# A change to a kernel

A Trainium2 kernel in raw Bass. Each change is traced through the code before it is run; then its result is given, and at the end why.

## The inputs

From the reference program:

~~~python
kernel_name = 'mk_conv_attn_hybrid_d4_conv_nhwc768_r4_7e69f8'
~~~

The reference program's inputs, by name, type and shape:

~~~text
x: float32 [8, 16, 16, 192]
L0_conv_qkv_w: float32 [192, 576]
L0_conv_qkv_b: float32 [576]
L0_conv_proj_w: float32 [192, 192]
L0_conv_proj_b: float32 [192]
L0_conv_rel_pos_h: float32 [27, 16]
L0_conv_rel_pos_w: float32 [27, 16]
L0_conv_norm1_w: float32 [192]
L0_conv_norm1_b: float32 [192]
L0_conv_norm2_w: float32 [192]
L0_conv_norm2_b: float32 [192]
L0_conv_fc1_w: float32 [192, 768]
L0_conv_fc1_b: float32 [768]
L0_conv_fc2_w: float32 [768, 192]
L0_conv_fc2_b: float32 [192]
L1_conv_w_qkv: float32 [192, 576]
L1_conv_b_qkv: float32 [576]
L1_conv_w_proj: float32 [192, 192]
L1_conv_b_proj: float32 [192]
L1_conv_rel_pos_h: float32 [63, 16]
L1_conv_rel_pos_w: float32 [63, 16]
L2_attn_W_kqv: float32 [192, 576]
L2_attn_b_kqv: float32 [576]
L2_attn_W_proj: float32 [192, 192]
L2_attn_b_proj: float32 [192]
L2_ffn_router_w: float32 [8, 192]
L2_ffn_w1: float32 [8, 512, 192]
L2_ffn_w2: float32 [8, 192, 512]
L3_attn_w_qkv: float32 [192, 576]
L3_attn_w_out: float32 [192, 192]
L3_attn_b_out: float32 [192]
L3_ffn_w_router: float32 [4, 192]
L3_ffn_gamma1: float32 [192]
L3_ffn_beta1: float32 [192]
L3_ffn_w1: float32 [1344, 192]
L3_ffn_b1: float32 [1344]
L3_ffn_w2: float32 [384, 960]
L3_ffn_b2: float32 [384]
~~~

## The kernel

This version passes the check below. Parts that the changes do not touch are left out, as marked.

~~~python
from contextlib import ExitStack
import numpy as np
import concourse.bass as bass
from concourse import mybir
F32 = mybir.dt.float32
BF16 = mybir.dt.bfloat16
ALU = mybir.AluOpType
ACT = mybir.ActivationFunctionType
AX = mybir.AxisListType
B, HH, WW, D = 8, 16, 16, 192
NTOK = HH * WW
HEADS, HD = 12, 16
QUADS, QH = 3, 4
IMGS = 2
TURNS = B // IMGS
T = IMGS * NTOK
TT = T // 128
CH = 96
WS = 14
# ... lines 20 to 23 left out
BLOCK = NPAD // 2
EB = 2 * WS
MLP = 4 * D
NM = MLP // 128
E2, I2 = 8, 512
EARLY = 5
E3 = 4
CAP = NTOK // 2
SEGS = [(0, 24), (24, 48), (48, 96), (96, 192)]
MASKED = -1e30
VW = 2 * HD
WL = 2 * QUADS * 128 + D
class Attn:
    def __init__(self, name, scale, rel=0, pad=False, causal=False):
        self.name, self.scale, self.rel, self.pad, self.causal = name, scale, rel, pad, causal
        kinds = ("pads", "full") if pad else ("full",)
        self.units = [(kind, 2 * s + k) for s in range(QUADS) for kind in kinds for k in range(2)]
        self.per = 2 * len(kinds)
        self.lag = 5 if pad else 3
L0 = Attn("l0", HD ** -0.5, rel=WS, pad=True)
L1 = Attn("l1", HD ** -0.5, rel=HH)
L2 = Attn("l2", HD ** -0.5, causal=True)
L3 = Attn("l3", D ** -0.5)
L4 = Attn("l4", HD ** -0.5)
# ... lines 48 to 58 stand in the diff
WITH_B2_HIDDEN = "SchShTShcWhScTScSVTScSVScV"
WITH_B2_NEXT = "ScnSnTSncWnScTScSVTScSVScV"
class Signals:
    def __init__(self, nc, ctx, loop, names, per):
        self.sem = {n: ctx.enter_context(nc.semaphore(f"{loop}_{n}")) for n in names}
        self.per = {n: per.get(n, 1) for n in names}
        self.made = dict.fromkeys(names, 0)
class Port:
    def __init__(self, signals):
        self.s = signals
        self.seen = dict.fromkeys(signals.sem, 0)
        self.base = dict(self.seen)
        self.stage(0, 0)
        self.starting = True
    def stage(self, turn, coming=None, rounds=0, looping=False):
        self.turn, self.coming, self.rounds, self.looping = turn, coming, rounds, looping
        self.starting = False
        self.seen["dve_step"] = 0
    def next(self, name, n=1):
        self.seen[name] += n
        return self.s.sem[name], self.rounds * self.s.per[name] + self.seen[name]
    def passed(self, name, n):
        self.seen[name] += n
    def mark(self):
        self.base = dict(self.seen)
    def behind(self, name, n):
        return self.base[name] + n > self.seen[name]
# ... lines 86 to 96 left out
NAMES = ["dve_step", "var_ready", "rstd_ready", "gvar_ready", "grstd_ready", "rows_ready", "turned", "xt_ready",
         "xt0_ready", "xt1_ready", "q01_mm", "q2k0_mm", "k12_mm", "v_mm", "q01_ready", "q2k0_ready", "k12_ready",
         "v_ready", "rel_mm", "rel_ready", "strips_ready", "packed", "n_var", "n_rstd", "n_rows", "n_turned", "n_xt0",
         "n_xt1", "sc_mm", "max_done", "neg_mm", "shift_done", "st_mm", "exp_done", "pv_mm", "at_ready", "back_mm",
         "div_done", "proj_mm", "fc1_mm", "h_ready", "fc2_mm", "stat_ready", "stat_mm", "gate_mm", "gate_in",
         "gate_exp", "turn_end", "waited"]
NAMES_B = ["dve_step", "pool_step", "var_ready", "rstd_ready", "rows_ready", "y_normed", "y_ready", "xg_ready", "turned", "xt_ready",
           "q01_mm", "q2k0_mm", "k12_mm", "v_mm", "q01_ready", "q2k0_ready", "k12_ready", "v_ready",
           "n_var", "n_rstd", "n_rows", "n_turned", "n_xt", "n_q01_mm", "n_q2k0_mm", "n_k12_mm", "n_v_mm", "n_q01_ready",
           "n_q2k0_ready", "n_k12_ready", "n_v_ready", "sc_mm", "max_done", "neg_mm", "shift_done", "st_mm", "exp_done",
           "pv_mm", "at_ready", "back_mm", "div_done", "proj_mm", "ffn2_mm", "fc1_mm", "h_ready", "gate_mm", "gate_in",
           "gate_exp", "choice_in", "choice_mm", "side_free", "turn_end", "waited"]
def play(plan, attend, **sides):
    at = dict.fromkeys("STVW", 0)
    for piece in plan:
# ... lines 112 to 114 left out
        elif sides[piece] is not None:
            next(sides[piece], None)
def start_a(q, run, jobs):
# ... lines 118 to 120 left out
    run(q, L0, 0, START_A, n=first(q, 1))
def round_a(q, run, jobs, more):
    first, a1, a2, a3 = jobs
    run(q, L0, 1, WITH_A1_L0, c=a1(q, 0))
    run(q, L1, 0, WITH_A1_L1, c=a1(q, 1))
    run(q, L1, 1, WITH_A2, c=a2(q, 0))
    run(q, L2, 0, WITH_A2, c=a2(q, 1))
    run(q, L2, 1, WITH_A3_L2, c=a3(q, 0), n=first(q, 0) if more else None)
    if more:
        run(q, L0, 0, WITH_A3_L0, c=a3(q, 1), n=first(q, 1))
# ... lines 131 to 135 left out
    for im in range(IMGS):
# ... lines 137 to 152 left out
def by_window(z, packed):
# ... lines 154 to 156 left out
    for hs, ws, at in parts:
        n = (hs.stop - hs.start) * (ws.stop - ws.start)
        if len(z.shape) == 2:
            out.append((z.rearrange("p (h w) -> p h w", h=HH)[:, hs, ws],
                        packed[:, at:at + n].rearrange("p (h w) -> p h w", h=hs.stop - hs.start)))
        else:
            out.append((z.rearrange("p s (h w) -> p s h w", h=HH)[:, :, hs, ws],
                        packed[:, :, at:at + n].rearrange("p s (h w) -> p s h w", h=hs.stop - hs.start)))
    return out
def program(nc, a, out, per):
    with ExitStack() as ctx:
# ... lines 168 to 176 left out
        xt = sb("xt", CH + 1, 2, T)
# ... lines 178 to 210 left out
        ties = sb("ties", 128, 2, NTOK)
# ... lines 212 to 223 left out
        hid2 = zone[:, 0:8 * T].rearrange("p (m t) -> p m t", m=8)
# ... lines 225 to 241 left out
        rw = sb("rw", 128, 2 * E2 * I2)
        n0, n1 = 2 * WS * 128, 2 * HH * 128
        relw = {"l0": rw[:, 0:n0].rearrange("p (a h n) -> p a h n", a=2, h=WS),
                "l1": rw[:, n0:n0 + n1].rearrange("p (a h n) -> p a h n", a=2, h=HH)}
        es = {"l0": rw[:, n0 + n1:n0 + n1 + NTOK], "l1": rw[:, n0 + n1 + NTOK:n0 + n1 + 2 * NTOK]}
        epad = sb("epad", 128, NPAD)
        moe1 = rw[0:CH, :].rearrange("p (c e i) -> p c e i", c=2, e=E2)
# ... lines 249 to 251 left out
        ffn1 = rw[0:CH + 1, 0:n2].rearrange("p (c n) -> p c n", c=2)
        ffn2 = rw[:, n2:n3].rearrange("p (m f n) -> p m f n", m=NM, f=2)
        ffn2a = rw[0:CH + 1, n3:n3 + 4 * D].rearrange("p (c f n) -> p c f n", c=2, f=2)
        cols = sb("cols", CH + 1, 2, 4)
        gb3 = sb("gb3", 128, 2, D)
        ident = sb("ident", 128, 128)
# ... lines 258 to 263 left out
        ps = ctx.enter_context(nc.psum_tensor("ps", [128, 8, 512], F32))
        ld_x, ld_x_rest, ld_qkv, ld_rel, ld_rest, ld_b, ld_moe, ld_late, ld_ffn = (
            sem(n) for n in ("ld_x", "ld_x_rest", "ld_qkv", "ld_rel", "ld_rest", "ld_b", "ld_moe", "ld_late",
                          "ld_ffn"))
# ... lines 268 to 271 left out
        sm = Signals(nc, ctx, "m", ["dve_step", "var_ready", "rstd_ready", "rows_ready", "turned", "xt0_ready",
# ... lines 273 to 275 left out
        loads_qkv = [(ident[:, :], a["ident"]), (cols[:, :, :], a["cols"]), (one16[:, :], a["one16"]), (wts["l0"], a["lw0"])]
        loads_rel = [(rw[:, 0:n0], a["relw0"]), (winrow[:, :], a["winrow"]), (es["l0"], a["es0"]), (epad[:, :], a["epad"]),
                     (kpad, a["kpad"]), (vpad[:, :, :], a["vpad"]), (tri[:, :], a["tri"])]
        loads_rest = [(fc1[:, :, :], a["fc1"]), (fc2[:, :, :], a["fc2"]), (fc2b[:, :], a["fc2b"]),
                      (ggrp[:, :], a["ggrp"]), (wts["l1"], a["lw1"]), (rw[:, n0:n0 + n1], a["relw1"]),
                      (es["l1"], a["es1"]), (wts["l2"], a["lw2"]), (rout[:, :, :], a["rout"]),
                      (wp[:, :, :, :], a["wp"])]
        loads_b = [(lw2[:, :, :, :], a["lwb"]), (gb3[:, :, :], a["gb3"]), (ties[:, :, :], a["ties"])]
# ... lines 284 to 293 left out
            for dst, src in loads_qkv:
                sp.dma_start(dst, src).then_inc(ld_qkv, 16)
            for dst, src in loads_rel:
                sp.dma_start(dst, src).then_inc(ld_rel, 16)
            for dst, src in loads_rest:
                sp.dma_start(dst, src).then_inc(ld_rest, 16)
            sp.dma_start(xall[:, TT:, :], tokens[:, TT:, :]).then_inc(ld_x_rest, 16)
            for dst, src in loads_b:
                sp.dma_start(dst, src).then_inc(ld_b, 16)
            sp.wait_ge(sa.sem["proj_mm"], (TURNS - 1) * 3 * IMGS + 2 * IMGS)
            sp.dma_start(moe1, a["moe1"]).then_inc(ld_moe, 16)
            sp.dma_start(moe2[:, 0:EARLY], a["moe2"][:, 0:EARLY]).then_inc(ld_moe, 16)
            sp.wait_ge(sa.sem["proj_mm"], TURNS * 3 * IMGS)
            sp.dma_start(moe2[:, EARLY:], a["moe2"][:, EARLY:]).then_inc(ld_late, 16)
            sp.wait_ge(sm.sem["turn_end"], TURNS)
            for dst, src in loads_ffn:
                sp.dma_start(dst, src).then_inc(ld_ffn, 16)
            with sp.Fori(0, TURNS) as t:
                sp.wait_ge(sbb.sem["turn_end"], (t + 1) * IMGS)
                sp.dma_start(out.rearrange("(t p) d -> p t d", p=128)[:, bass.ds(t * TT, TT), :],
                             turn_x(t)).then_inc(stored, 16)
            sp.wait_ge(stored, 16 * TURNS)
        @block.tensor
# ... lines 317 to 325 stand in the diff
                    for j in range(2):
                        r0 = 32 * (2 * (i % 2) + j)
                        r, rr = slice(r0, r0 + 32), slice(r0, r0 + 32)
                        if kind == "pads":
                            o = ps[:, j, 0:NPAD]
                            if at == 0:
                                last = mm(o, qb[r, im, s, 128:NTOK], kpad[r, s, :], True, False)
                            else:
                                last = mm(o, relt[rr, im, s, 128:NTOK], epad[rr, :], False, True)
                            continue
                        half = at // 2 if l.rel else at
                        hs = slice(half * 128, half * 128 + 128)
                        o = ps[:, j, half * NTOK:(half + 1) * NTOK]
                        if l.causal:
                            last = pe.matmul(ps[:, j, half * 128:half * 256 + 128], qb[r, im, s, hs],
                                             kb[r, im, s, 0:128 + 128 * half], start=False, stop=True,
                                             skip_group_check=True)
                        elif l.rel and at % 2:
                            last = mm(o, relt[rr, im, s, hs], es[l.name][rr, :], False, True)
                        else:
                            last = mm(o, qb[r, im, s, hs], kb[r, im, s, :], True, not l.rel)
                    return last
                def second_scores(unit, at):
                    kind, i = unit
                    s = i // 2
                    for j in range(2):
# ... lines 352 to 354 left out
                        if kind == "pads":
                            ks = slice(half * BLOCK, (half + 1) * BLOCK)
                            o = ps[0:BLOCK, 2 + j, half * EDGE:(half + 1) * EDGE]
                            if at % 2 == 0:
                                last = mm(o, kpad[r, s, ks], qm[r, s, INNER:], True, False)
                            else:
                                last = mm(o, epad[rr, ks], relt[rr, im, s, INNER:], False, True)
# ... lines 362 to 367 left out
                        elif l.rel and at % 2:
                            last = mm(o, es[l.name][rr, hs], relt[rr, im, s, :], False, True)
                        else:
                            last = mm(o, kb[r, im, s, hs], qm[r, s, :], True, not l.rel)
                    return last
                def masks(front, back):
                    wide = [128, 2, 128]
                    for j in range(2):
                        if front is not None:
                            pe.matmul(ps[:, j, :].rearrange("p (f k) -> p f k", f=2)[:, :, 0:128], ident16[:, :],
                                      tri16[:, :].unsqueeze(1).to_broadcast(wide), start=True, stop=False,
                                      skip_group_check=True)
                        if back is not None:
                            pe.matmul(ps[:, 2 + j, :].rearrange("p (f k) -> p f k", f=2)[:, :, 0:128], tri16[:, :],
                                      ident16[:, :].unsqueeze(1).to_broadcast(wide), start=True, stop=False,
                                      skip_group_check=True)
                def scores(k):
# ... lines 385 to 387 left out
                    if front and k and q.behind("max_done", k):
                        pe.wait_ge(*q.to("max_done", k))
                    if back:
                        if q.behind("shift_done", b // l.per + 1):
                            pe.wait_ge(*q.to("shift_done", b // l.per + 1))
                        if b and q.behind("exp_done", b):
                            pe.wait_ge(*q.to("exp_done", b))
# ... lines 395 to 403 left out
                        if at < parts2:
                            last = second_scores(back, at)
                            if at == parts2 - 1:
                                last.then_inc(*q.adds("st_mm"))
                def shift(s):
                    if q.behind("max_done", l.per * (s + 1)):
                        pe.wait_ge(*q.to("max_done", l.per * (s + 1)))
                    for half in range(2):
                        last = pe.transpose(ps[:, 5, half * 128:half * 128 + 128], neg[:, s % 2, half, :], ident[:, :])
                    last.then_inc(*q.adds("neg_mm"))
                def values(s):
                    if q.behind("exp_done", l.per * (s + 1)):
                        pe.wait_ge(*q.to("exp_done", l.per * (s + 1)))
                    bank, t0 = (4, s * NTOK) if s < 2 else (5, NTOK)
                    for k in range(2):
                        c0 = 128 * k if l.causal else 0
                        for j in range(QH):
                            last = mm(ps[32 * j:32 * j + 32, bank, t0 + c0:t0 + NTOK], vb[:, im, k, s * QH + j, :],
                                      pk[:, (2 * s + j // 2) % 4, j % 2, k, 0:NTOK - c0], k == 0, k == 1)
                        if l.pad and k == 0:
                            for block in range(2):
                                for j in range(QH):
                                    mm(ps[32 * j:32 * j + 32, bank, t0 + INNER:t0 + NTOK], vpad[:, s * QH + j, :],
# ... lines 427 to 437 stand in the diff
                            if l.rel:
                                pe.wait_ge(*q.next("strips_ready"))
                            if l.pad:
                                pe.wait_ge(*q.next("packed"))
                                pe.wait_ge(const_ready, 1)
                            q.mark()
                        scores(k)
                    elif kind == "T":
                        shift(k)
                    elif kind == "W":
# ... lines 448 to 453 stand in the diff
                return piece
            def run(q, l, im, plan, **sides):
                play(plan, paired(q, l, im), **sides)
            def flip(q, z, im):
                for c in range(2):
                    for i in range(2):
                        last = pe.transpose(ps[0:CH + 1, 6 + c, i * 128:(i + 1) * 128],
                                            z[:, 2 * im + i, c * CH:c * CH + CH + 1], ident[:, :])
                last.then_inc(*q.adds("turned"))
            def quad_b(l, xi, s, bank, at):
                for c in range(2):
                    last = mm(ps[:, bank, at:at + NTOK], wts[l.name][:, c, s * 128:(s + 1) * 128], xi[:, c, :],
                              c == 0, c == 1)
                return last
            def value_rows(l, xi, bank):
                for i in range(2):
                    for c in range(2):
                        last = mm(ps[:, bank, i * D:(i + 1) * D], xi[:, c, i * 128:(i + 1) * 128],
                                  wts[l.name][:, c, 768:768 + D], c == 0, c == 1)
                return last
            def qkv_a(q, l, im):
                xi = xt[:, :, im * NTOK:(im + 1) * NTOK]
                xk = xp if l.pad else xi
                quad_b(l, xi, 0, 6, 0)
                quad_b(l, xi, 1, 6, NTOK).then_inc(*q.adds("q01_mm"))
                yield
                quad_b(l, xi, 2, 7, 0)
                quad_b(l, xk, 3, 7, NTOK).then_inc(*q.adds("q2k0_mm"))
                yield
                pe.wait_ge(*q.next("q01_ready"))
                quad_b(l, xk, 4, 6, 0)
                quad_b(l, xk, 5, 6, NTOK).then_inc(*q.adds("k12_mm"))
                yield
                pe.wait_ge(*q.next("q2k0_ready"))
                value_rows(l, xk, 7).then_inc(*q.adds("v_mm"))
                yield
                if l.rel:
                    rwt = relw[l.name]
                    if l.pad:
                        pe.wait_ge(ld_rel, 16 * len(loads_rel))
# ... lines 494 to 499 stand in the diff
                            last = pe.matmul(o[:, :, k, :], rwt[:, 0, at % l.rel, :], qi[:, :, at, :],
                                             start=k == 0, stop=True, skip_group_check=True)
                        last.then_inc(*q.adds("rel_mm"))
# ... lines 503 to 508 stand in the diff
                            last = pe.matmul(o[:, :, :, k], rwt[:, 1, at % l.rel, :], qi[:, :, :, at],
                                             start=k == 0, stop=True, skip_group_check=True)
                        last.then_inc(*q.adds("rel_mm"))
                        yield
            def first_a(q, im):
                yield
                yield
                pe.wait_ge(*q.next("n_rows"))
                rows_in = 2 * (1 - im)
                for c in range(2):
                    for i in range(2):
                        last = pe.transpose(ps[0:CH + 1, 6 + c, i * 128:(i + 1) * 128],
                                            xn[:, rows_in + i, c * CH:c * CH + CH + 1], ident[:, :])
                last.then_inc(*q.adds("n_turned"))
                yield
                pe.wait_ge(*q.next("n_xt0"))
                pe.wait_ge(*q.next("n_xt1"))
                yield from qkv_a(q, L0, im)
            def project(q, l, im):
                for i in range(2):
                    t0 = im * NTOK + i * 128
                    for c in range(2):
                        last = mm(ps[:, 6, i * D:(i + 1) * D], xt[:, c, t0:t0 + 128], wp[:, LAYERS.index(l), c, :],
# ... lines 532 to 537 stand in the diff
                for i in range(2):
                    t0 = im * NTOK + i * 128
                    for c in range(2):
                        last = mm(ps[:, 6, i * n:(i + 1) * n], xt[0:CH, c, t0:t0 + 128], w[:, c, :], c == 0, c == 1)
                last.then_inc(*q.adds("gate_mm"))
                yield
# ... lines 544 to 550 stand in the diff
                pe.wait_ge(*q.next("xt0_ready"))
                pe.wait_ge(*q.next("xt1_ready"))
                for k, bank in enumerate((6, 7, 6)):
                    if k == 2:
                        pe.wait_ge(*q.next("h_ready"))
                    for m in (2 * k, 2 * k + 1):
                        for c in range(2):
                            last = mm(ps[:, bank, m % 2 * NTOK:(m % 2 + 1) * NTOK], fc1[:, c, m * 128:(m + 1) * 128],
                                      xi[:, c, :], c == 0, c == 1)
                    last.then_inc(*q.adds("fc1_mm"))
                    yield
                pe.wait_ge(*q.next("h_ready"))
                for i in range(2):
                    o = ps[:, 7, i * D:(i + 1) * D]
                    mm(o, ones[0:1, :], fc2b[:, :], True, False)
                    for m in range(NM):
                        if i == 0 and m == 4:
                            pe.wait_ge(*q.next("h_ready"))
                        last = mm(o, hid[:, m, i * 128:(i + 1) * 128], fc2[:, m, :], False, m == NM - 1)
                    if i:
                        last.then_inc(*q.adds("fc2_mm"))
                    yield
                pe.wait_ge(*q.next("rows_ready"))
                flip(q, x, im)
                yield
                pe.wait_ge(*q.next("stat_ready"))
                mm(ps[0:CH, 6, NTOK:NTOK + 2], ggrp[:, :], gst[:, 0, :]).then_inc(*q.adds("stat_mm"))
                yield
                pe.wait_ge(*q.next("stat_ready"))
# ... lines 580 to 592 stand in the diff
                yield from qkv_a(q, L2, im)
# ... lines 594 to 600 stand in the diff
                pe.wait_ge(*q.next("gate_in"))
                yield
            def first_b(q, im):
                t_bank, q01_bank, q2k0_bank, k12_bank, v_bank = (0, 1, 2, 3, 2) if im else (2, 3, 2, 0, 1)
                yield
                yield
                pe.wait_ge(*q.next("n_rows"))
                for c in range(2):
                    for i in range(2):
                        at = c * NTOK + i * 128
                        last = pe.transpose(ps[0:CH + 1, t_bank, at:at + 128], xn[:, 2 * im + i, c * CH:c * CH + CH + 1],
                                            ident[:, :])
                last.then_inc(*q.adds("n_turned"))
                yield
                pe.wait_ge(*q.next("n_xt"))
                quad_b(L3, xp, 0, q01_bank, 0)
                quad_b(L3, xp, 1, q01_bank, NTOK).then_inc(*q.adds("n_q01_mm"))
                yield
                if im:
                    pe.wait_ge(*q.next("n_q01_ready"))
                    yield
                quad_b(L3, xp, 2, q2k0_bank, 0)
                quad_b(L3, xp, 3, q2k0_bank, NTOK).then_inc(*q.adds("n_q2k0_mm"))
                yield
# ... lines 625 to 638 left out
            def hidden_b(q, im):
                xi = xt[:, :, im * NTOK:(im + 1) * NTOK]
                for k, bank in enumerate((2, 3, 2)):
                    if k == 2:
                        pe.wait_ge(*q.next("h_ready"))
                    for m in (2 * k, 2 * k + 1):
                        for c in range(2):
                            last = mm(ps[:, bank, m % 2 * NTOK:(m % 2 + 1) * NTOK], ffn1[:, c, m * 128:(m + 1) * 128],
# ... lines 647 to 651 left out
            def back(q, im, free):
# ... lines 653 to 655 left out
                elif free:
                    pe.wait_ge(*q.next(free))
                pe.wait_ge(*q.next("at_ready"))
                for i in range(2):
                    for s in range(QUADS):
                        last = pe.transpose(ps[:, 6 + i, s * 128:(s + 1) * 128], ou[:, s, i * 128:(i + 1) * 128],
                                            ident[:, :])
# ... lines 663 to 668 left out
            def chain_b1(q, im):
                yield from back(q, im, "after qkv" if im else "side_free")
                yield from project(q, L3, im)
                pe.wait_ge(*q.next("rows_ready"))
                flip(q, lx, im)
                yield
                yield from gate_logits(q, rout[:, :, E2:E2 + E3], im)
                pe.wait_ge(*q.next("choice_in"))
                pe.sem_inc(*q.adds("waited"))
                for e in range(E3):
                    for half in range(2):
                        at = (e % 2) * NTOK + half * 128
                        last = pe.transpose(ps[:, 6 + e // 2, at:at + 128],
                                            p4[:, half, e:e + 1].to_broadcast([128, 128]), ident[:, :])
# ... lines 683 to 686 left out
                pe.sem_inc(*q.adds("waited"))
                for half in range(2):
                    for e in range(E3):
                        for k in range(3):
                            last = mm(ps[:, 6, half * E3 + e:half * E3 + e + 1], ahead[:, e, 2 * k + half, :],
# ... lines 692 to 710 left out
            def chain_b2(q, im):
                yield from back(q, im, "side_free" if im else "after qkv")
                h = hids[im]
                for i in range(2):
                    o = ps[:, 6, i * D:(i + 1) * D]
                    rows_i = slice(i * 128, (i + 1) * 128)
                    for m in range(4):
                        mm(o, h[:, m, rows_i], ffn2[:, m, 0, :], m == 0, False)
                    yield
                    for m in range(4, NM):
                        mm(o, h[:, m, rows_i], ffn2[:, m, 0, :], False, False)
                    for c in range(2):
                        t0 = im * NTOK + i * 128
                        last = mm(o, xt[:, c, t0:t0 + 128], ffn2a[:, c, 0, :], False, c == 1)
# ... lines 725 to 739 left out
            mm(ps[:, 0, 0:E2], ones[:, :], imp[:, :]).then_inc(imp_mm, 1)
            def over(q):
                pe.wait_ge(*q.next("rows_ready"))
                for c in range(2):
                    n = CH + c
                    for i in range(TT):
                        last = pe.transpose(ps[0:n, c, i * 128:(i + 1) * 128], xn[:, i, c * CH:c * CH + n],
                                            ident[:, :])
                    last.then_inc(*q.adds("turned"))
            def up(q, e):
                for m in range(4):
                    if e:
                        pe.wait_ge(*q.next("h_ready"))
                    for c in range(2):
                        last = mm(ps[:, m, :], moe1[:, c, e, m * 128:(m + 1) * 128], xt[0:CH, c, :],
                                  c == 0, c == 1)
                    last.then_inc(*q.adds("fc1_mm"))
            def down(q, e, more):
# ... lines 758 to 765 left out
                for i in range(TT):
                    o = ps[:, 4 + 2 * (e % 2) + i // 2, (i % 2) * D:(i % 2 + 1) * D]
                    for m in range(4):
                        last = mm(o, hid2[:, 4 * (e % 2) + m, i * 128:(i + 1) * 128], moe2[:, e, m, :],
# ... lines 770 to 802 left out
        def _(act):
            def paired(q, l):
                n = len(l.units)
                def exponents(b):
                    kind, i = l.units[b]
                    if q.behind("st_mm", b + 1):
                        act.wait_ge(*q.to("st_mm", b + 1))
                    if i >= 4:
                        if q.behind("pv_mm", (i - 4) // 2 + 1):
# ... lines 812 to 815 left out
                    elif l.causal:
# ... lines 817 to 821 left out
                    act.activation(dst, src, ACT.Exp).then_inc(*q.adds("exp_done"))
                def piece(kind, k):
# ... lines 824 to 828 left out
                    elif kind == "V" and k == QUADS - 1:
                        act.wait_ge(*q.to("pv_mm", QUADS))
                        quads01 = ps[:, 4, :].rearrange("p (s t) -> p s t", s=2)
                        quad2 = ps[:, 5, NTOK:T].rearrange("p (s t) -> p s t", s=1)
# ... lines 833 to 870 left out
                            act.wait_ge(*q.next("rel_mm"))
                            act.activation(relt[:, im, :, half * 128:(half + 1) * 128],
                                           ps[:, 6 + half, 0:QUADS * 128].rearrange("p (s t) -> p s t", s=QUADS),
                                           ACT.Copy).then_inc(*q.adds("rel_ready"))
                        yield
                    q.passed("rel_mm", 4 if l.pad else 2)
                    yield
                    yield
            def keep_xt0(q, im, w):
                return act.activation(xt[0:CH, 0, im * NTOK:(im + 1) * NTOK], ps[0:CH, 6, 0:NTOK], ACT.Identity,
                                      scale=cols[0:CH, 0, w:w + 1], bias=cols[0:CH, 0, w + 1:w + 2])
            def first_a(q, im):
                yield
                yield
                act.wait_ge(*q.next("n_turned"))
                keep_xt0(q, im, 0)
                for z, packed in by_window(ps[0:CH, 6, 0:NTOK], xp[0:CH, 0, :]):
                    ins = act.activation(packed, z, ACT.Identity, scale=cols[0:CH, 0, 0:1], bias=cols[0:CH, 0, 1:2])
                ins.then_inc(*q.adds("n_xt0"))
                yield
                yield from qkv_a(q, L0, im)
            def chain_a1(q, im):
                yield
# ... lines 894 to 899 stand in the diff
                for k, bank in enumerate((6, 7, 6)):
                    act.wait_ge(*q.next("fc1_mm"))
                    act.activation(hid[:, 2 * k:2 * k + 2, :].rearrange("p m t -> p (m t)"), ps[:, bank, :],
                                   ACT.Gelu).then_inc(*q.adds("h_ready"))
                    yield
                yield
                yield
# ... lines 907 to 912 stand in the diff
                yield
                yield from qkv_a(q, L1, im)
            def chain_a2(q, im):
                yield
# ... lines 917 to 928 stand in the diff
                yield
                yield from gate_exp(q, im)
                yield
            def first_b(q, im):
                t_bank, q01_bank, q2k0_bank, k12_bank, v_bank = (0, 1, 2, 3, 2) if im else (2, 3, 2, 0, 1)
                yield
                yield
                act.wait_ge(*q.next("n_turned"))
                act.activation(xp[:, :, :], ps[0:CH + 1, t_bank, :].rearrange("p (c t) -> p c t", c=2), ACT.Copy)\
                    .then_inc(*q.adds("n_xt"))
                yield
                act.wait_ge(*q.next("n_q01_mm"))
                act.activation(q3[:, im, 0:2, :].rearrange("p s t -> p (s t)"), ps[:, q01_bank, :], ACT.Copy)\
                    .then_inc(*q.adds("n_q01_ready"))
                yield
                if im:
                    yield
                act.wait_ge(*q.next("n_q2k0_mm"))
                act.activation(q3[:, im, 2, :], ps[:, q2k0_bank, 0:NTOK], ACT.Copy)
                keys(L3, k3[:, im, 0, :], ps[:, q2k0_bank, NTOK:T]).then_inc(*q.adds("n_q2k0_ready"))
                yield
                if not im:
                    yield
# ... lines 952 to 966 left out
            def chain_b1(q, im):
# ... lines 968 to 973 left out
                yield from gate_exp(q, im)
# ... lines 975 to 1033 left out
        def _(pool):
# ... lines 1035 to 1043 left out
            def chain_b1(q, im):
# ... lines 1045 to 1047 left out
                g3 = gb3[:, :, :].unsqueeze(2).to_broadcast([128, 2, 2, D])
# ... lines 1049 to 1058 left out
                pool.sem_inc(*q.adds("waited"))
# ... lines 1060 to 1104 left out
        def _(dve):
# ... lines 1106 to 1131 left out
            def divide(q):
# ... lines 1133 to 1136 left out
                dve.tensor_tensor(att[:, :, 0:D].rearrange("p i (h d) -> p i h d", h=HEADS), z[:, :, :, 0:HD],
                                  rsum[:, :, :].unsqueeze(3).to_broadcast([128, 2, HEADS, HD]),
                                  ALU.mult).then_inc(*q.adds("div_done"))
            def position_sums(q, l, im):
                if l.pad and q.starting and im == 0:
                    dve.wait_ge(ld_rel, 16 * len(loads_rel))
                    dve.tensor_copy(tri16[:, :], tri[:, :])
                    dve.tensor_copy(ident16[:, :], ident[:, :])
                    dve.tensor_scalar(kpad, kpad, L0.scale, one16[:, 0:1], ALU.mult, ALU.add).then_inc(const_ready, 1)
                def put(z, at, n, w):
                    dst = relt[:, im, :, at:at + n * w].rearrange("p s (h w) -> p s h w", h=n)
                    row = winrow[:, at:at + n * w].rearrange("p (h w) -> p h w", h=n)
                    return dve.tensor_tensor(dst, z, row.unsqueeze(1).to_broadcast([128, QUADS, n, w]), ALU.add)
# ... lines 1150 to 1183 left out
            def qkv_a(q, l, im):
# ... lines 1185 to 1191 left out
                if l.rel:
                    yield from position_sums(q, l, im)
            def paired(q, l, im):
                qb = bufs[l.name][0]
                n = len(l.units)
                def row_max(u):
                    if q.behind("sc_mm", u + 1):
# ... lines 1199 to 1218 left out
                def shift(s):
                    if q.behind("neg_mm", s + 1):
# ... lines 1221 to 1223 left out
                def piece(kind, k):
# ... lines 1225 to 1229 left out
                    elif kind == "T":
# ... lines 1231 to 1246 left out
            def probabilities(q, n, im):
# ... lines 1248 to 1252 left out
                dve.tensor_tensor(gl[:, i2, 0:n], lg, gm[:, i2].unsqueeze(2).to_broadcast([128, 2, n]),
# ... lines 1254 to 1259 left out
                return gs[:, i2].unsqueeze(2).to_broadcast([128, 2, n])
# ... lines 1261 to 1272 left out
            def query_key(l, query, key, bank):
                dve.tensor_copy(query, bank[:, 0:NTOK])
                return dve.tensor_scalar(key, bank[:, NTOK:T], l.scale, one16[:, 0:1], ALU.mult, ALU.add)
            def normalise(q, part, im, src, dst, to=None):
                dve.wait_ge(*q.next(("rstd_ready", "n_rstd")[part]))
                to = im if to is None else to
                for i in range(2):
                    k = 2 * im + i
                    ins = dve.tensor_scalar(dst[:, 2 * to + i, 0:D], src[:, k, 0:D], mvs[:, part, k, 0:1],
                                            rstds2[:, part, k:k + 1], ALU.subtract, ALU.mult)
                return ins
            def first_a(q, im):
                dve.sem_inc(*q.adds("waited"))
                moments(q, 1, im, turn_x(q.coming), 1e-5)
                yield
                dve.sem_inc(*q.adds("waited"))
                normalise(q, 1, im, turn_x(q.coming), xn, 1 - im).then_inc(*q.adds("n_rows"))
                yield
                dve.wait_ge(*q.next("n_turned"))
                keep_xt1(im, 0)
                for z, packed in by_window(ps[0:CH + 1, 7, 0:NTOK], xp[:, 1, :]):
                    ins = dve.tensor_scalar(packed, z, cols[:, 1, 0:1], cols[:, 1, 1:2], ALU.mult, ALU.add)
                ins.then_inc(*q.adds("n_xt1"))
                yield
                yield from qkv_a(q, L0, im)
            def chain_a1(q, im):
                divide(q)
# ... lines 1300 to 1307 stand in the diff
                keep_xt1(im, 2).then_inc(*q.adds("xt1_ready"))
                yield
                for _ in range(4):
                    yield
                residual(q, "fc2_mm", 7, im).then_inc(*q.adds("rows_ready"))
                yield
                dve.wait_ge(*q.next("turned"))
                for c in range(2):
                    ins = dve.bn_stats(stats[0:CH, c, :], ps[0:CH, 6 + c, 0:NTOK])
                ins.then_inc(*q.adds("dve_step"))
                dve.wait_ge(*q.own("dve_step"))
                for c in range(2):
                    ins = dve.bn_aggr(mv[0:CH, c, :], stats[0:CH, c, :])
                ins.then_inc(*q.adds("dve_step"))
                dve.wait_ge(*q.own("dve_step"))
                dve.tensor_copy(gst[:, 0, :], mv[0:CH, 0:2, 0]).then_inc(*q.adds("stat_ready"))
                yield
                gmean, gvar = ps[0:CH, 6, NTOK:NTOK + 2], ps[0:CH, 6, NTOK + 2:NTOK + 4]
                dve.wait_ge(*q.next("stat_mm"))
                dve.tensor_tensor(gbi[0:CH, :], gst[:, 0, :], gmean, ALU.subtract).then_inc(*q.adds("dve_step"))
                dve.wait_ge(*q.own("dve_step"))
                dve.tensor_tensor(gbi[0:CH, :], gbi[0:CH, :], gbi[0:CH, :], ALU.mult).then_inc(*q.adds("dve_step"))
                dve.wait_ge(*q.own("dve_step"))
                dve.tensor_tensor(gst[:, 1, :], gbi[0:CH, :], mv[0:CH, 0:2, 1], ALU.add).then_inc(*q.adds("stat_ready"))
# ... lines 1332 to 1337 stand in the diff
                dve.scalar_tensor_tensor(out=gbi[0:CH, :], in0=gmean, scalar=-1.0, in1=gsc[0:CH, :],
                                         op0=ALU.mult, op1=ALU.mult).then_inc(*q.adds("stat_ready"))
                dve.wait_ge(*q.next("stat_ready", 3))
                dve.tensor_scalar(xt[:, 1, im * NTOK:(im + 1) * NTOK], ps[0:CH + 1, 7, 0:NTOK],
                                  gsc[:, 1:2], gbi[:, 1:2], ALU.mult, ALU.add).then_inc(*q.adds("xt1_ready"))
# ... lines 1343 to 1359 stand in the diff
                yield from qkv_a(q, L2, im)
            def chain_a3(q, im):
# ... lines 1362 to 1368 stand in the diff
                r = probabilities(q, E2, im)
                dve.tensor_tensor(pall[:, bass.ds(q.turn * TT + 2 * im, 2), :], ge[:, 2 * im:2 * im + 2, :], r,
                                  ALU.mult).then_inc(*q.adds("turn_end"))
                yield
                yield
            def first_b(q, im):
                dve.sem_inc(*q.adds("waited"))
                moments(q, 1, im, turn_x(q.coming), 1e-5)
                yield
                dve.sem_inc(*q.adds("waited"))
                normalise(q, 1, im, turn_x(q.coming), xn).then_inc(*q.adds("n_rows"))
                yield
                yield
                yield
                if im:
                    yield
                yield
                if not im:
                    yield
                yield
                yield
                yield
            def hidden_b(q, im):
                for _ in range(4):
                    yield
            def chain_b1(q, im):
# ... lines 1395 to 1400 left out
                normalise(q, 0, im, x, lx).then_inc(*q.adds("rows_ready"))
                dve.wait_ge(*q.next("rows_ready"))
# ... lines 1403 to 1409 left out
                dve.tensor_tensor(gl[:, i2, 0:E3], lg, gm[:, i2].unsqueeze(2).to_broadcast([128, 2, E3]),
# ... lines 1411 to 1417 left out
                r = gs[:, i2].unsqueeze(2).to_broadcast([128, 2, E3])
# ... lines 1419 to 1421 left out
                for e in range(E3):
# ... lines 1423 to 1425 left out
                    dve.scalar_tensor_tensor(out=ahead[:, e, 0:2, :], in0=row, scalar=p4[:, 0, e:e + 1],
                                             in1=ties[:, 0, :], op0=ALU.is_le, op1=ALU.mult)
                    dve.scalar_tensor_tensor(out=ahead[:, e, 2, :], in0=row[:, 0:128], scalar=p4[:, 0, e:e + 1],
                                             in1=ties[:, 1, 128:NTOK], op0=ALU.is_lt, op1=ALU.mult)
                    dve.scalar_tensor_tensor(out=ahead[:, e, 3, :], in0=row[:, 128:NTOK],
                                             scalar=p4[:, 1, e:e + 1], in1=ties[:, 0, 0:128],
                                             op0=ALU.is_le, op1=ALU.mult)
                    ins = dve.scalar_tensor_tensor(out=ahead[:, e, 4:6, :], in0=row, scalar=p4[:, 1, e:e + 1],
                                                   in1=ties[:, 1, :], op0=ALU.is_lt, op1=ALU.mult)
# ... lines 1435 to 1450 left out
                for e, (c0, c1) in enumerate(SEGS):
                    ins = dve.tensor_tensor(xg[:, i2, c0:c1], yb[:, i2, c0:c1],
                                            sel[:, :, e:e + 1].to_broadcast([128, 2, c1 - c0]), ALU.mult)
# ... lines 1454 to 1460 left out
            def chain_b2(q, im):
# ... lines 1462 to 1471 left out
                for e, (c0, c1) in enumerate(SEGS):
                    ins = dve.tensor_tensor(yb[:, i2, c0:c1],
                                            ps[:, 6, 0:2 * D].rearrange("p (i d) -> p i d", i=2)[:, :, c0:c1],
                                            gate[:, im, :, e:e + 1].to_broadcast([128, 2, c1 - c0]), ALU.mult)
# ... lines 1476 to 1522 left out
            ob = order[:, :].unsqueeze(1).to_broadcast([128, TT, E2])
# ... lines 1524 to 1526 left out
            def gates(q):
# ... lines 1528 to 1531 left out
                for k in range(2):
                    dve.tensor_reduce(gm[:, :], cw[:, :, :], AX.X, ALU.max).then_inc(*q.adds("dve_step"))
                    dve.wait_ge(*q.own("dve_step"))
                    gmb = gm[:, :].unsqueeze(2).to_broadcast([128, TT, E2])
# ... lines 1536 to 1552 left out
                dve.tensor_tensor(cw[:, :, :], cw[:, :, :],
                                   rrun[:, :].unsqueeze(1).to_broadcast([128, TT, E2]), ALU.mult)\
# ... lines 1555 to 1560 left out
                dve.tensor_tensor(cw[:, :, :], cw[:, :, :],
                                   gs[:, :].unsqueeze(2).to_broadcast([128, TT, E2]), ALU.mult)\
                                       .then_inc(*q.adds("dve_step"))
                dve.wait_ge(*q.own("dve_step"))
            def experts(q, more):
# ... lines 1566 to 1568 left out
                for e in range(E2):
# ... lines 1570 to 1577 left out
                    if more and e == 3:
                        norm(q, range(TT), turn_x(q.coming), xn, 1e-5, "rows_ready")
                    if more and e == 6:
                        over(q)
                dve.sem_inc(*q.adds("waited"))
# ... lines 1583 to 1585 left out
            norm(q, range(TT), turn_x(0), xn, 1e-5, "rows_ready")
# ... lines 1587 to 1637 left out
def rel_weights(rh, rw, n):
    o = np.zeros((QH, 32, 2, n, QH, 2, RR), np.float32)
    idx = np.arange(n)[:, None] - np.arange(n)[None, :] + n - 1
    for j in range(QH):
        for axis, table in enumerate((rh, rw)):
# ... lines 1643 to 1646 left out
def constants():
# ... lines 1648 to 1669 left out
    ties = np.stack([np.hstack([i[:, None] < i[None, :], all_ones]),
                     np.hstack([all_ones, i[:, None] > i[None, :]])], 1).astype(np.float32)
    return {"es0": strips(e0), "es1": strips(e1), "epad": strips(epad), "winrow": strips(winrow),
            "one16": one16, "ties": ties, "tri": np.where(i[None, :] > i[:, None], MASKED, 0).astype(np.float32),
            "ident": np.eye(128, dtype=np.float32),
            "ggrp": np.where(c[:, None] == c[None, :], 1 / 6, 0).astype(np.float32)}
def kernel(**inputs):
    import concourse.bacc as bacc
    from concourse.bass_utils import run_bass_kernel_spmd as run
# ... lines 1679 to 1690 left out
    w1t = i["L3_ffn_w1"].T
# ... lines 1692 to 1701 left out
    for n, name in enumerate(("norm1_w", "norm1_b", "norm2_w", "norm2_b")):
        cols[0:CH, :, n] = i["L0_conv_" + name].reshape(2, CH).T
# ... lines 1704 to 1710 left out
    a["rout"] = np.concatenate([by_chunk(i["L2_ffn_router_w"].T), by_chunk(i["L3_ffn_w_router"].T)], 2)
# ... lines 1712 to 1714 left out
    w2t = i["L3_ffn_w2"].T.reshape(MLP + D, 2, D)
# ... lines 1716 to 1727 left out
~~~

## The check

Each version is built for the chip and then run in the instruction-level simulator with its race detector on. The run must end, and the outputs must be finite and agree with the reference within bounds. A version can fail by a data race, a semaphore race, a deadlock, NaN or inf, wrong values, a read of memory that it has not written, or a refusal by the build. The simulator fills memory that was never written with NaN and refuses most reads of bytes that still belong to an earlier tile.

## Change 1, to the kernel above

~~~diff
--- before.py
+++ after.py
@@ -48,11 +48,11 @@
 LAYERS = L0, L1, L2, L3
 PAIRS = 6
 START_A = "SnSnSnSnTSnSnSnSnTSnSnVSnSTSSVSSSV"
-WITH_A1_L0 = "ScScScScTScccScScScTScScVScScTScScVScScScVc"
-WITH_A1_L1 = "ScScTScScTScccScVcTScSVcScVcccccccc"
-WITH_A2 = "ScScTScSTScSVTcScSVcScV"
-WITH_A3_L2 = "ScnSncTScSTScSVTcScnSVnSnVnnnnnn"
-WITH_A3_L0 = "ScnSncScScTScScnSSnTSnSnVSnSnTSnSnVSnSSV"
+WITH_A1_L0 = "ScScScSWTcScScScScTScScVcScScTWScVSWWcScScScccVccc"
+WITH_A1_L1 = "ScScWTScSWTcScWScccVcTcScScVcScWVcWWcccccccc"
+WITH_A2 = "ScScWTScSWWTcSWcWSVTcScScVcScV"
+WITH_A3_L2 = "ScSncWTScSWWTcSWcWSVTcnSccSnVnSnVnnnnnn"
+WITH_A3_L0 = "ScnScnScSWTcScScSccSnTSnSnVSnSnTSnSnVSnSnSV"
 PLAIN = "SSTSSTSSVTSSVSV"
 WITH_B1_NEXT = "nSncSncTSncnWWnScWTScSVTcSncSVScnVcnWcc"
 WITH_B1_HIDDEN = "nScnhSchTSchWWhScWTScSVTcSncWSVScnVcnWcc"
@@ -317,9 +317,12 @@
         def _(pe):
             def mm(o, w, m, start=True, stop=True):
                 return pe.matmul(o, w, m, start=start, stop=stop)
+            def fill(o, z):
+                mm(o, ident[:, :], z)
             def paired(q, l, im):
                 qb, kb, vb = bufs[l.name]
                 n = len(l.units)
+                valued = []
                 def first_scores(unit, at):
                     kind, i = unit
                     s = i // 2
@@ -427,11 +430,13 @@
                                        pkp[:, (2 * s + j // 2) % 4, j % 2, block, :], False, False)
                     last.then_inc(*q.adds("pv_mm"))
                 def warm():
-                    if q.behind("exp_done", n):
-                        o = ps[:, 4, NTOK:T]
+                    z = rw[:, 0:NTOK] if l in (L0, L1, L2) else ties[:, 0, :]
+                    if len(valued) < 2:
+                        fill(ps[:, 4, NTOK:T], z)
+                    elif len(valued) == 2:
+                        fill(ps[:, 5, NTOK:T], z)
                     else:
-                        o = ps[:, 2, 0:NTOK]
-                    mm(o, ident[:, :], ties[:, 0, :])
+                        fill(ps[:, 2, 0:NTOK], z)
                 def piece(kind, k):
                     if kind == "S":
                         if k == 0:
@@ -448,6 +453,7 @@
                         warm()
                     else:
                         values(k)
+                        valued.append(k)
                         if k == QUADS - 1:
                             q.ended(("max_done", "exp_done"), n)
                             q.ended(("shift_done",), QUADS)
@@ -494,6 +500,7 @@
                     qi = (qn if l.pad else qt[:, im]).rearrange("p s (h w) -> p s h w", h=HH)
                     for half in range(2):
                         pe.wait_ge(*q.next("v_ready" if half else "k12_ready"))
+                        fill(ps[:, 6 + half, 0:NTOK], rw[:, 0:NTOK])
                         o = ps[:, 6 + half, 0:QUADS * 128].rearrange("p (s h w) -> p s h w", s=QUADS, h=8)
                         for k in range(8):
                             at = 8 * half + k
@@ -503,6 +510,7 @@
                         yield
                     for half in range(2):
                         pe.wait_ge(*q.next("rel_ready"))
+                        fill(ps[:, 6 + half, 0:NTOK], rw[:, 0:NTOK])
                         o = ps[:, 6 + half, 0:QUADS * 128].rearrange("p (s h w) -> p s h w", s=QUADS, h=HH)
                         for k in range(8):
                             at = 8 * half + k
@@ -532,6 +540,10 @@
                                   c == 0, c == 1)
                 last.then_inc(*q.adds("proj_mm"))
                 yield
+            def normed(q):
+                yield
+                yield
+                pe.wait_ge(*q.next("rows_ready"))
             def gate_logits(q, w, im):
                 n = w.shape[2]
                 pe.wait_ge(*q.next("xt_ready"))
@@ -544,7 +556,7 @@
             def chain_a1(q, im):
                 yield from back(q, im, None)
                 yield from project(q, L0, im)
-                pe.wait_ge(*q.next("rows_ready"))
+                yield from normed(q)
                 flip(q, xn, im)
                 yield
                 xi = xt[:, :, im * NTOK:(im + 1) * NTOK]
@@ -580,13 +592,14 @@
                 mm(ps[0:CH, 6, NTOK + 2:NTOK + 4], ggrp[:, :], gst[:, 1, :]).then_inc(*q.adds("stat_mm"))
                 q.passed("stat_ready", 1)
                 yield
+                yield
                 pe.wait_ge(*q.next("xt0_ready"))
                 pe.wait_ge(*q.next("xt1_ready"))
                 yield from qkv_a(q, L1, im)
             def chain_a2(q, im):
                 yield from back(q, im, "after qkv" if im else None)
                 yield from project(q, L1, im)
-                pe.wait_ge(*q.next("rows_ready"))
+                yield from normed(q)
                 flip(q, xn, im)
                 yield
                 pe.wait_ge(*q.next("xt_ready"))
@@ -594,7 +607,7 @@
             def chain_a3(q, im):
                 yield from back(q, im, None if im else "after qkv")
                 yield from project(q, L2, im)
-                pe.wait_ge(*q.next("rows_ready"))
+                yield from normed(q)
                 flip(q, xn, im)
                 yield
                 yield from gate_logits(q, rout[:, :, 0:E2], im)
@@ -894,6 +907,8 @@
                 keep_xt(q, im)
                 yield
                 yield
+                yield
+                yield
                 act.wait_ge(*q.next("turned"))
                 keep_xt0(q, im, 2).then_inc(*q.adds("xt0_ready"))
                 yield
@@ -907,6 +922,7 @@
                 q.passed("turned", 1)
                 yield
                 yield
+                yield
                 act.wait_ge(*q.next("stat_ready", 3))
                 act.activation(xt[0:CH, 0, im * NTOK:(im + 1) * NTOK], ps[0:CH, 6, 0:NTOK], ACT.Identity,
                                scale=gsc[0:CH, 0:1], bias=gbi[0:CH, 0:1]).then_inc(*q.adds("xt0_ready"))
@@ -917,12 +933,16 @@
                 keep_xt(q, im)
                 yield
                 yield
+                yield
+                yield
                 keep_xt(q, im)
                 yield
                 yield from qkv_a(q, L2, im)
             def chain_a3(q, im):
                 yield
                 keep_xt(q, im)
+                yield
+                yield
                 yield
                 yield
                 keep_xt(q, im)
@@ -1300,8 +1320,10 @@
                 yield
                 q.passed("turned", 1)
                 yield
+                yield
                 first_residual(q, im)
                 moments(q, 0, im, x, 1e-5)
+                yield
                 normalise(q, 0, im, x, xn).then_inc(*q.adds("rows_ready"))
                 yield
                 dve.wait_ge(*q.next("turned"))
@@ -1332,6 +1354,7 @@
                 yield
                 dve.wait_ge(*q.next("stat_mm"))
                 dve.tensor_scalar(ve[0:CH, 0:2], gvar, 1e-5, None, ALU.add).then_inc(*q.adds("gvar_ready"))
+                yield
                 dve.wait_ge(*q.next("grstd_ready"))
                 dve.tensor_copy(gsc[0:CH, :], rstd[0:CH, 0:2]).then_inc(*q.adds("dve_step"))
                 dve.wait_ge(*q.own("dve_step"))
@@ -1343,17 +1366,19 @@
                 yield
                 yield from qkv_a(q, L1, im)
             def later_norm(q, im, keep):
+                yield
                 residual(q, "proj_mm", 6, im).then_inc(*q.adds("dve_step"))
                 dve.wait_ge(*q.own("dve_step"))
                 if keep:
                     dve.tensor_copy(image_x(q.turn, im), x[:, 2 * im:2 * im + 2, 0:D])
                 moments(q, 0, im, x, 1e-5)
+                yield
                 normalise(q, 0, im, x, xn).then_inc(*q.adds("rows_ready"))
             def chain_a2(q, im):
                 divide(q)
                 yield
                 yield
-                later_norm(q, im, False)
+                yield from later_norm(q, im, False)
                 yield
                 yield
                 q.passed("turned", 2)
@@ -1362,7 +1387,7 @@
                 divide(q)
                 yield
                 yield
-                later_norm(q, im, True)
+                yield from later_norm(q, im, True)
                 yield
                 yield
                 q.passed("turned", 2)
~~~

### Trace

1. Hunks in order.
 - Plans `WITH_A1_L0`, `WITH_A1_L1`, `WITH_A2`, `WITH_A3_L2`, `WITH_A3_L0`: piece order altered, `W` pieces added in loop A.
 - `fill(o, z)`: a matmul with stationary `ident`, moving `z`, start and stop both true. `valued` list added.
 - `warm`: moving operand becomes `rw[:, 0:NTOK]` for L0, L1, L2; target is bank 4 upper half, bank 5 upper half or bank 2 lower half.
 - `values` piece: `valued.append(k)`.
 - PE `qkv_a`: a fill into bank 6 or 7, columns 0:256, before each group of `rel` matmuls.
 - `normed`: two yields before the wait on `rows_ready`, used in `chain_a1`, `chain_a2`, `chain_a3`; one more PE yield before L1's `xt0_ready` wait.
 - ACT chains: two yields before the second `keep` in each chain, one more before `stat_ready`.
 - DVE chains: a yield before the first residual, one before `normalise`, one before `grstd_ready`; `later_norm` becomes a generator entered with `yield from`.

2. Are the fill operands legal? `ident` is `sb("ident", 128, 128)`, `rw[:, 0:NTOK]` is 128 by 256, and the output is 128 by 256 in one PSUM bank. Moving size 256 is within 512, and both inputs are in SBUF. The shapes match the earlier `mm(o, ident[:, :], ties[:, 0, :])`. This closes on the shapes.

3. Who writes `rw[:, 0:256]` first? `n0 = 2 * 14 * 128 = 3584`, so columns 0:256 lie inside `(rw[:, 0:n0], a["relw0"])`, one of `loads_rel`. PE executes `pe.wait_ge(ld_rel, 16 * len(loads_rel))` in the L0 `qkv_a`, before the first fill there. The first L0 attention needs that `qkv_a`'s output, so the later warms come behind the same wait on the PE queue. The bytes are initialised for the start.

4. Do the fills in `qkv_a` disturb the position sums? For half 0 the PE waits `k12_ready`, then fills bank 6 columns 0:256; for half 1 it waits `v_ready`, then fills bank 7. The next matmul into that bank has `start=k == 0`, which is true for k = 0. The Trainium skill's PSUM page says that such a matmul clears the written bits of the whole 2 KiB bank over the quadrants written. The fill's bits are therefore gone; k = 1..7 write other columns, find clear bits and overwrite. For the second pair the wait is `rel_ready`, and the fill is placed after it, so it sits under the same guard as the matmul that follows. TensorE matmuls complete in program order, so the fill cannot land after them. No damage here.

5. Does a warm fill damage values sums? In `values(s)`, s = 0 uses bank 4 columns 0:256, s = 1 uses bank 4 columns 256:512, s = 2 uses bank 5 columns 256:512. While `len(valued) < 2`, the fill goes to bank 4 upper. With one value done, its s = 0 sum is closed, and losing bits does not change data. `values(1)` starts with `k == 0` and overwrites the fill. With two done, the fill goes to bank 5 upper, which `values(2)` later overwrites. With three done it is bank 2.

6. Can the bank 5 fill meet DVE reading `neg` transposes in bank 5 columns 0:256? In `WITH_A1_L0` the end of the middle reads `...ScScTWScVSWWc`. There are 12 units, `per` 4, lag 5. The third T follows 12 S pieces; the next S is k = 12 with b = 7, the one after V is k = 13 with b = 8, and that one waits `shift_done` of 8 // 4 + 1 = 3. The two W pieces come after that S, so DVE has finished the third shift. The question closes for this plan by `pe.wait_ge(*q.to("shift_done", b // l.per + 1))`.

7. Who else writes `rw` while loop A runs? The SP queue has:
 `sp.wait_ge(sa.sem["proj_mm"], (TURNS - 1) * 3 * IMGS + 2 * IMGS)` and then `sp.dma_start(moe1, a["moe1"])`.
 `moe1 = rw[0:CH, :]` rearranged over c, e, i, so it covers partitions 0:96 and columns 0:2 * 8 * 512 = 8192, the whole width. That includes `rw[0:96, 0:256]`.
 With B = 8 and IMGS = 2, TURNS = 4, and the threshold is 3 * 6 + 4 = 22.

8. When does `proj_mm` reach 22? `project` increments once per call, and each image calls it in `chain_a1`, `chain_a2` and `chain_a3`: 6 per turn. Three full turns give 18. In the last turn the order in `round_a` is a1(0) 19, a1(1) 20, a2(0) 21, a2(1) 22. The call a2(q, 1) is the side of `run(q, L2, 0, WITH_A2, c=a2(q, 1))`. The DMA is released during that run of L2 image 0.

9. Who read `rw` after count 22 in the former code? `relw` of L0 and L1 is read in `qkv_a`, and `es` in L0 and L1 scores. L1 image 1 attention ran as `run(q, L1, 1, WITH_A2, c=a2(q, 0))`, before a2(1) projects. L2 has `rel=0`, so its scores and `qkv_a` read no `rw`. The former `warm` read `ties`, a separate tensor. The threshold 22 was thus the last use of `rw` in loop A.

10. Who reads it now after count 22? The last turn then executes `run(q, L2, 1, WITH_A3_L2, c=a3(q, 0), n=None)`. The `n` pieces are skipped by `elif sides[piece] is not None`, but W goes to the attention's piece and calls `warm()`. In `"ScSncWTScSWWTcSWcWSVTcnSccSnVnSnVnnnnnn"` five W pieces precede the first V, all with `len(valued)` = 0. Each runs `fill(ps[:, 4, NTOK:T], z)` with `z = rw[:, 0:NTOK]`, since `l in (L0, L1, L2)` holds for L2.

11. Does anything order those reads against the DMA? The DMA waits only for `proj_mm` at 22, an increment on a matmul earlier in PE program order than all five fills. It covers PE reads up to that matmul and none after. The printed `WITH_A3_L2` path for PE has waits on `max_done`, `shift_done`, `exp_done`, `at_ready`, `rows_ready` and the like; no printed wait there names `ld_moe`. Even if one existed, it would have to come before the first W, while `moe1` is a load for the later expert phase. The DMA writes partitions 0:96, columns 0:256, as PE streams the same bytes. SBUF's separate engine and DMA ports concern speed, not order. The two accesses are unordered on every schedule.

12. Is the result harmless, so that the values stay right? The fill output is overwritten by `values(1)`, so the outputs need not change. The race detector still sees a DMA write and a PE read of the same bytes with no order.

13. Remaining hunks: are the yields matched? `later_norm` is now a generator and both callers use `yield from`, so its body runs. PE `normed` adds two yields, ACT adds two, and DVE adds one before the residual and one before `normalise`: two on each. For L1's group statistics each of the three adds one. No cycle shows from these counts. The hidden parts of `back` are left out and are not guessed at.

14. Weighing: the arithmetic fills and the bank 5 case traced close. The unordered pair is the `moe1` load into `rw[0:CH, :]` against the W fills of L2 image 1 in the last turn, possibly also late W pieces of L2 image 0. It needs no unlucky timing. The forecast is a data race on `rw` in SBUF.

Verdict before the run: it fails with a data race (chance of passing: 4 in 100).

### Result

The version failed with a data race.

~~~text
RaceCondition: Single-core race (core 0)
READ(rw) without proper synchronization with prior op WRITE(rw) that updates ld_moe to 16, but this READ only waited on ld_moe >= 0. The prior op is SDMA packets on HWDGE queue of SP (qSPDynamicHW) engines 0,1,2,3,4,5,6,7,8,9,10,11,12,13,14,15 (#26 on engine 0).
Prior Instruction I-79 :  SP DMACopy wait:S[a_proj_mm]>=22 out=[dt.float32@rw_set:[[8192, 96], [1, 8192]]] in=[dt.float32@in_moe1_set:[[8192, 96], [1, 8192]]] queue=qSPDynamicHW mode=Copy oob_is_err=True cce_op=AluOpType.bypass single_packet=False ant_dge_precooked=True  update:S[ld_moe]+=16
Current Instruction I-3191 :  PE Matmult out=[dt.float32@ps_set+2304:[[4096, 128], [1, 256]]] in=[dt.float32@rw_set:[[8192, 128], [1, 256]], dt.float32@ident_set:[[128, 128], [1, 128]]] start_tensor_calc=True stop_tensor_calc=True tile_size=(128, 128) tile_position=(0, 0) 
~~~

## Trying a fix

Steps 7 to 11 found this fault. I-79 is the `moe1` load, released at `a_proj_mm` 22; I-3191 is a `warm` fill into PSUM offset 2304 (bank 4, column 256) reading `rw[:, 0:256]` unordered with it. L2 fills must read data left alone; loaded `ident` qualifies.

~~~diff
--- before.py
+++ after.py
@@ -319,4 +319,6 @@
                 return pe.matmul(o, w, m, start=start, stop=stop)
             def fill(o, z):
+                if len(z.shape) == 3:
+                    o = o.rearrange("p (f k) -> p f k", f=2)
                 mm(o, ident[:, :], z)
             def paired(q, l, im):
@@ -431,5 +433,8 @@
                     last.then_inc(*q.adds("pv_mm"))
                 def warm():
-                    z = rw[:, 0:NTOK] if l in (L0, L1, L2) else ties[:, 0, :]
+                    if l is L2:
+                        z = ident[:, :].unsqueeze(1).to_broadcast([128, 2, 128])
+                    else:
+                        z = rw[:, 0:NTOK] if l in (L0, L1) else ties[:, 0, :]
                     if len(valued) < 2:
                         fill(ps[:, 4, NTOK:T], z)
~~~

With L2 reading `ident`, the remaining `rw` fills belong to L0 and L1, and in the last turn they precede the 22nd `proj_mm` in PE order, so the `moe1` wait covers them. The broadcast moving operand has 256 elements, matching the two-block view of the output. The new risk is that fp32 broadcast shape; a hidden PSUM race in other fills is the larger one. Both look smaller than the chance of a pass. Chance of passing: 83 in 100.

The patched version passed the check.

The run confirms that `fill` accepts the three-dimensional `ident` operand and that no second fault shows; the patched version was not run on a chip. The patch cures the race, adds no wait, and keeps the early `moe1` load and every `W` piece. That no left-out line rewrites `ident` was a guess. Raising the `proj_mm` threshold to 24 was another place to mend, at the price of a later load; it was not run, and it rests on left-out lines for where the last turn calls `a3(q, 1)`.

## Why change 1 failed

The deciding rule comes from code and message: a semaphore incremented by an earlier matmul does not cover later reads of the buffer that its waiter overwrites. Before the change the plans of loop A held no `W`, `warm` read `ties`, and the last reads of `rw` in that loop were those of L1, ahead of count 22. On a chip (not run) the code indicates no harm: the fill's result is discarded, `values(1)` overwrites bank 4, and a read cannot alter the DMA's data.

The trace in hindsight. The forecast of a data race was right. Steps 7 to 11 decided it, though the message does not tell L2 image 0 from L2 image 1. Step 6 rested on left-out lines for b = k - lag and tested one plan only; step 5 left the bank 2 target unchecked. The patched version keeps the same plans and fill targets, so its run settles both for the simulator, and likewise the yield counts of step 13. Its outputs agreed, but the unchanged values that step 12 expects of the failing version were not shown by a run.

To carry over. When filler work is given a new source buffer, find every write to that buffer, DMA loads included. Check that each filler read is ordered with it, in the last turn too: for example, the write waits for a count made by that matmul or a later one, or the read waits for the write to complete.
